# A change to a kernel

A Trainium2 kernel in raw Bass. Each change is traced through the code before it is run; then its result is given, and at the end why.

## The inputs

The reference program's inputs, by name, type and shape:

~~~text
x: float32 [4, 256, 128]
ctx_1024: float32 [4, 256, 128]
mask_Bx1xSxS2_fk1: float32 [4, 1, 256, 256]
mask_Bx1xSxS2_bf1: bool [4, 1, 256, 256]
L0_attn_w_q: float32 [128, 16, 64]
L0_attn_w_k: float32 [128, 16, 64]
L0_attn_w_v: float32 [128, 16, 64]
L0_attn_w_o: float32 [128, 16, 64]
L0_xattn_Wq: float32 [128, 128]
L0_xattn_Wk: float32 [128, 128]
L0_xattn_Wv: float32 [128, 128]
L0_ffn_rhs: float32 [128, 128]
L1_attn_in_proj_w: float32 [512, 128]
L1_attn_conv_w: float32 [256, 1, 4]
L1_attn_conv_b: float32 [256]
L1_attn_x_proj_w: float32 [40, 256]
L1_attn_dt_proj_w: float32 [256, 8]
L1_attn_dt_proj_b: float32 [256]
L1_attn_A_log: float32 [256, 16]
L1_attn_D: float32 [256]
L1_attn_out_proj_w: float32 [128, 256]
L1_attn_conv_b_w: float32 [256, 1, 4]
L1_attn_conv_b_b: float32 [256]
L1_attn_x_proj_b_w: float32 [40, 256]
L1_attn_dt_proj_b_w: float32 [256, 8]
L1_attn_dt_proj_b_b: float32 [256]
L1_attn_A_b_log: float32 [256, 16]
L1_attn_D_b: float32 [256]
L1_xattn_wq: float32 [128, 128]
L1_xattn_bq: float32 [128]
L1_xattn_wk: float32 [128, 128]
L1_xattn_bk: float32 [128]
L1_xattn_wv: float32 [128, 128]
L1_xattn_bv: float32 [128]
L1_xattn_wo: float32 [128, 128]
L1_xattn_bo: float32 [128]
L1_ffn_ln_gamma: float32 [128]
L1_ffn_ln_beta: float32 [128]
L1_ffn_fc1_q: int32 [128, 512]
L1_ffn_fc1_scales: float32 [1, 512]
L1_ffn_fc1_bias: float32 [512]
L1_ffn_fc2_q: int32 [512, 128]
L1_ffn_fc2_scales: float32 [4, 128]
L1_ffn_fc2_bias: float32 [128]
L2_attn_Wq: float32 [128, 128]
L2_attn_Wk: float32 [128, 128]
L2_attn_Wv: float32 [128, 128]
L2_attn_Wg: float32 [128, 128]
L2_attn_Wgk1: float32 [128, 16]
L2_attn_Wgk2: float32 [16, 128]
L2_attn_bgk2: float32 [128]
L2_attn_gamma: float32 [128]
L2_attn_beta: float32 [128]
L2_attn_Wout: float32 [128, 128]
L2_xattn_Wsym: float32 [1, 64]
L2_xattn_Wq: float32 [192, 128]
L2_xattn_bq: float32 [128]
L2_xattn_Wk: float32 [192, 128]
L2_xattn_bk: float32 [128]
L2_xattn_Wv: float32 [192, 128]
L2_xattn_bv: float32 [128]
L2_xattn_Wo: float32 [128, 128]
L2_xattn_bo: float32 [128]
L2_xattn_distance_scale: float32 [1]
L2_xattn_parity_strength: float32 [1]
L2_xattn_localization_length: float32 [1]
L2_ffn_router_w: float32 [8, 128]
L2_ffn_w_gate: float32 [8, 176, 128]
L2_ffn_w_up: float32 [8, 176, 128]
L2_ffn_w_down: float32 [8, 128, 176]
L3_attn_wq: float32 [128, 128]
L3_attn_bq: float32 [128]
L3_attn_wk: float32 [128, 128]
L3_attn_bk: float32 [128]
L3_attn_wv: float32 [128, 128]
L3_attn_bv: float32 [128]
L3_attn_wo: float32 [128, 128]
L3_attn_bo: float32 [128]
L3_attn_rot_cos: float32 [512, 4]
L3_attn_rot_sin: float32 [512, 4]
L3_xattn_Wq: float32 [128, 128]
L3_xattn_Wkv: float32 [16, 128]
L3_xattn_Wc: float32 [128, 128]
L3_ffn_wqkv: float32 [2, 128, 1536]
L3_ffn_q_scale: float32 [2, 64]
L3_ffn_k_scale: float32 [2, 64]
L3_ffn_wo: float32 [2, 512, 128]
L3_ffn_ln_g: float32 [2, 128]
L3_ffn_ln_b: float32 [2, 128]
L3_ffn_w1: float32 [2, 128, 682]
L3_ffn_b1: float32 [2, 682]
L3_ffn_w2: float32 [2, 341, 128]
L3_ffn_b2: float32 [2, 128]
~~~

## The kernel

This version passes the check below. Parts that the changes do not touch are left out, as marked.

~~~python
import math
from contextlib import ExitStack
import numpy as np
import concourse.bass as bass
from concourse import mybir
F32 = mybir.dt.float32
U32 = mybir.dt.uint32
U8 = mybir.dt.uint8
I32 = mybir.dt.int32
ACT = mybir.ActivationFunctionType
ALU = mybir.AluOpType
AX = mybir.AxisListType
P = 128
B = 4
S = 256
T = B * S
# ... lines 17 to 24 left out
        self.nc, self.stack, self.dram, self.fields = nc, stack, dram, fields
# ... lines 26 to 28 left out
        self.bank = [stack.enter_context(nc.psum_tensor(f"bank{i}", [P, HALF], F32)) for i in range(8)]
# ... lines 30 to 37 left out
        return sum(n for g, _, _, n in self.fields.values() if g == group)
    def w(self, name):
        group, at, rows, n = self.fields[name]
        if group == "const":
            return self.const[0:rows, at:at + n]
        assert group == self.group, (group, self.group)
        return self.arena[self.stages.index(group) % 2][0:rows, at:at + n]
# ... lines 45 to 65 left out
        self.eng, self.sem, self.n, self.reg, self.per = eng, sem, 0, None, 0
    def link(self, ins):
        ins.then_inc(self.sem, 1)
        self.n += 1
        if self.reg is None:
            self.eng.wait_ge(self.sem, self.n)
        else:
            self.eng.wait_ge(self.sem, self.reg * self.per + self.n)
# ... lines 74 to 79 left out
def stream(K, tag, jobs, banks=8, dve_first=None, act_last=None, on_pool=None):
# ... lines 81 to 87 left out
        sem = Sems(nc, stack, tag)
        product_done = sem("product_done")
        taken = {"act": sem("taken_by_act"), "dve": sem("taken_by_dve")}
        block = stack.enter_context(nc.Block())
# ... lines 92 to 103 left out
        def _(act):
            for j, (eng, _, _, evacuate) in enumerate(jobs):
                if eng == "act":
                    act.wait_ge(product_done, j + 1)
                    evacuate(K.bank[j % banks]).then_inc(taken["act"], 1)
            if act_last:
                act_last(act)
        if on_pool:
            @block.gpsimd
            def _(pool):
                on_pool(pool)
        @block.vector
        def _(dve):
            K.chain = Chain(dve, sem("dve_own"))
            if dve_first:
                dve_first(dve)
            for j, (eng, _, _, evacuate) in enumerate(jobs):
                if eng == "dve":
                    dve.wait_ge(product_done, j + 1)
                    evacuate(K.bank[j % banks]).then_inc(taken["dve"], 1)
def weights_wait(K, sp, tag):
    i = K.stages.index(tag)
    K.group = tag
# ... lines 127 to 135 left out
        def _(sp):
            weights_wait(K, sp, tag)
def add_and_norm(K, tag, products=None, bias=None, y=None, add=None):
    nc, x = K.nc, K.x
    with ExitStack() as stack:
        sem = Sems(nc, stack, tag)
# ... lines 142 to 145 left out
        rooted, logged, own = sem("rooted"), sem("logged"), sem("dve_own")
        average = K.w("average")
        xh = [x[:, h * HALF:(h + 1) * HALF] for h in range(2)]
        block = stack.enter_context(nc.Block())
# ... lines 150 to 191 left out
def attention(K, tag, H, DH, q, k, v, outT, mask, masked_from, batches=B):
# ... lines 193 to 197 left out
    ident = K.w("ident")
# ... lines 199 to 201 left out
    with ExitStack() as stack:
        sem = Sems(nc, stack, tag)
        def sb(name, shape, dt=F32):
            return stack.enter_context(nc.sbuf_tensor(f"{tag}_{name}", shape, dt))
# ... lines 206 to 211 left out
        recip_done, scaled, turned = sem("recip_done"), sem("scaled"), sem("turned")
        taken = [sem("taken_by_dve"), sem("taken_by_act")]
        pv_done, out_taken = sem("pv_done"), sem("out_taken")
        block = stack.enter_context(nc.Block())
# ... lines 216 to 271 left out
        def _(act):
            def exponentials(i, side):
                act.wait_ge(max_done, 2 * i + side + 1)
                if i >= NB:
                    act.wait_ge(turned, 2 * (i - NB) + 2)
# ... lines 277 to 282 left out
            def take(i):
                act.wait_ge(turned, 2 * i + 2)
                if i >= NT:
                    act.wait_ge(pv_done, i - NT + 1)
                nc.scalar.activation(probsT[:, i % NT, 1], turned_bank[1][:, 0:WIDTH], ACT.Copy).then_inc(taken[1], 1)
# ... lines 288 to 294 left out
        def _(dve):
            nc.vector.tensor_copy(mask_bf[:], mask).then_inc(mask_ready, 1)
# ... lines 297 to 309 left out
            def take(i):
                dve.wait_ge(turned, 2 * i + 1)
                if i >= NT:
                    dve.wait_ge(pv_done, i - NT + 1)
                nc.vector.tensor_copy(probsT[:, i % NT, 0], turned_bank[0][:, 0:WIDTH]).then_inc(taken[0], 1)
            def take_out(i):
                b, g = units[i]
                dve.wait_ge(pv_done, i + 1)
                nc.vector.tensor_copy(outT[:, g, b * S:(b + 1) * S], out_bank[i % 2][:, 0:S]).then_inc(out_taken, 1)
# ... lines 319 to 329 left out
        def _(pool):
            for i in range(NU):
                pool.wait_ge(recip_done, i + 1)
                for sc in range(2):
                    part = probs[:, i % NB, :, columns[sc]]
                    last = nc.gpsimd.tensor_tensor(part, part, rsum[:, i % NB, :, sc:sc + 1].to_broadcast(
                        [P, 2, keys[sc].stop]), ALU.mult)
                last.then_inc(scaled, 1)
BF16 = mybir.dt.bfloat16
H8, DH8, NG8 = 16, 8, 4
# ... lines 340 to 345 left out
    sb = lambda name, shape, dt=F32: K.stack.enter_context(nc.sbuf_tensor(name, shape, dt))
    K.ident_bf, K.minus_rows = sb("ident_bf", [P, P], BF16)[:], sb("minus_rows", [P, 2, P], BF16)
    with nc.Block() as block:
        @block.vector
        def _(dve):
            nc.vector.tensor_copy(K.ident_bf, K.w("ident"))
            nc.vector.tensor_copy(K.minus_rows[:].rearrange("p t c -> p (t c)"), K.w("minus_rows"))
def head_buffers(K):
    sb = lambda name, shape, dt=F32: K.stack.enter_context(K.nc.sbuf_tensor(name, shape, dt))
    K.v_heads = sb("v_heads", [P, 2 * B, NG8, 4, 32])
    K.shiftsT, K.nothing = sb("shiftsT", [P, 2, 2, 2, 64], BF16), sb("nothing", [P, 8])
def clear_head_buffers(K, pool, cleared):
    nc = K.nc
    nc.gpsimd.memset(K.nothing[:], 0.0)
    nc.gpsimd.memset(K.shiftsT[:], 0.0)
    nc.gpsimd.memset(K.v_heads[:], 0.0).then_inc(cleared, 1)
    pool.wait_ge(cleared, 1)
# ... lines 363 to 369 stand in the diff
    SPB = 2 * NG8
    GATHER_AT, SUMS_AT, WARM = SPB + 3, SPB + 5, 4
    with ExitStack() as stack:
        def sb(name, shape, dt=F32):
            return stack.enter_context(nc.sbuf_tensor(f"{tag}_{name}", shape, dt))
        slots = nc.dram_tensor(f"{tag}_slots", (6, DH8, H8, B, 2, S), BF16, kind="Internal").ap()
        parts = [sb("k_parts", [P, 3, T], BF16), sb("q_parts", [P, 3, T], BF16)]
        rest = sb("rest", [P, 2, T])
        rows = sb("rows", [P, 2 * NG8, B, 2, S], BF16)
# ... lines 379 to 388 left out
        sem = Sems(nc, stack, tag)
# ... lines 390 to 392 left out
        stored, rows_in = [sem(f"stored{b}") for b in range(B)], [sem(f"rows_in{b}") for b in range(B)]
# ... lines 394 to 400 left out
        block = stack.enter_context(nc.Block())
# ... lines 402 to 404 left out
        source = (k, q)
# ... lines 406 to 419 left out
        def _(sp):
            for b in range(B):
                if b >= 1:
                    sp.wait_ge(rows_in[b - 1], 16 * 2)
                count = 0
                for part, ready in ((0, rounded), (1, rounded2), (2, split)):
                    for n in (KEYS, QUERIES):
# ... lines 427 to 435 stand in the diff
                                 slots[:, :, 8 * side:8 * side + 8, b].rearrange("s d h n t -> (s d) h (n t)")
                                 ).then_inc(rows_in[b], 16)
        @block.tensor
        def _(pe):
            if masked:
                for at in (1, 3):
                    last = nc.tensor.matmul(shifted_bank[at][:], K.w("ident"), K.x[:, 0:HALF], start=True, stop=True)
# ... lines 443 to 445 left out
                nc.tensor.matmul(out_bank[:], K.w("ident"), K.x[:, 0:HALF], start=True, stop=True)
            def row(n, side, p, c=None):
# ... lines 448 to 543 left out
        def _(act):
# ... lines 545 to 583 left out
            def invert_sums(b):
# ... lines 585 to 589 left out
                nc.scalar.activation(inv[:], inv[:], ACT.Exp, scale=-1.0).then_inc(inverted, 1)
# ... lines 591 to 606 left out
        def _(pool):
# ... lines 608 to 620 left out
            own = 0
            for n in range(NQ):
# ... lines 623 to 631 left out
                pool.wait_ge(pool_own, own + 1)
                nc.gpsimd.tensor_tensor(rest8, peak, part[0], ALU.subtract).then_inc(pool_own, 1)
                pool.wait_ge(pool_own, own + 2)
                nc.gpsimd.tensor_tensor(part[1], rest8, zero, ALU.add).then_inc(pool_own, 1)
                pool.wait_ge(pool_own, own + 3)
# ... lines 637 to 639 left out
        def _(dve):
# ... lines 641 to 664 left out
                last.then_inc(max_done, 1)
            def normalise(b):
                first, last = gathered[:, 0:S], gathered[:, S:2 * S]
                dve.wait_ge(inverted, b + 1)
                nc.vector.scalar_tensor_tensor(out=first, in0=first, scalar=K.w("first_rows"), in1=inv[:],
                                               op0=ALU.mult, op1=ALU.mult)
                nc.vector.scalar_tensor_tensor(out=last, in0=last, scalar=K.w("last_rows"), in1=inv[:],
# ... lines 672 to 680 stand in the diff
                    for side in range(2):
                        maximum(2 * (p + LEAD) + side)
                if p > SUMS_AT and (p - 2 - SUMS_AT) % SPB == 0:
                    normalise((p - 2 - SUMS_AT) // SPB)
            normalise(B - 1)
def halves(ap):
    return [ap[:, h * HALF:(h + 1) * HALF] for h in range(2)]
def copy_job(K, eng, rows, n, pairs, dst):
    def evacuate(bank):
        src = bank[0:rows, 0:n]
# ... lines 691 to 697 left out
def L0_attn(K):
    nc, x = K.nc, K.x
    H, DH = 16, 64
    NG = H // 2
    weights_in(K, "L0_attn")
    with ExitStack() as stack:
        outT = stack.enter_context(nc.sbuf_tensor("L0_attn_outT", [P, NG, T], F32))
        with ExitStack() as inner:
            q, k = (inner.enter_context(nc.sbuf_tensor(f"L0_attn_{n}", [P, NG, T], F32)) for n in "qk")
            v = inner.enter_context(nc.sbuf_tensor("L0_attn_v", [P, 2 * B, H * DH], F32))
            jobs = []
# ... lines 709 to 719 left out
            attention(K, "L0_attn_core", H, DH, q, k, v, outT,
                      mask=K.w("L0_attn.causal").rearrange("p (c m) -> p c m", c=2), masked_from=(0, P))
        add_and_norm(K, "L0_attn_norm", lambda h: [(K.w("L0_attn.wo")[:, g * P:(g + 1) * P],
                                                    outT[:, g, h * HALF:(h + 1) * HALF]) for g in range(NG)])
def L0_xattn(K):
    nc, x, ctx = K.nc, K.x, K.ctx
    weights_in(K, "L0_xattn")
    W = lambda n: K.w("L0_xattn." + n)
    decay = W("decayT").rearrange("p (c s) -> p c s", c=2)
    with ExitStack() as stack:
        def sb(name, shape):
            return stack.enter_context(nc.sbuf_tensor(f"L0_xattn_{name}", shape, F32))
        q, k, v = sb("q", [P, T]), sb("k", [P, T]), sb("v", [P, 2 * B, P])
        turned = sb("turned", [P, 2, 2, HALF])
        kept = sb("kept", [P, B, 2, S])
        with ExitStack() as inner:
            sem = Sems(nc, inner, "L0_xattn_project")
            product_done, turned_done, v_taken = sem("product_done"), sem("turned_done"), sem("v_taken")
            own = sem("dve_own")
# ... lines 739 to 741 left out
            def _(pe):
                for i, (src, w, ws, _, _, _) in enumerate(sides):
                    for h in range(2):
# ... lines 745 to 747 left out
                        last.then_inc(product_done, 1)
                for c4 in range(2):
                    pe.wait_ge(own, 3 * (c4 + 1))
                    for c in range(4):
                        tok = (4 * c4 + c) * P
                        last = nc.tensor.matmul(K.bank[2 * c4][:, c * P:(c + 1) * P], ctx[:, tok:tok + P], W("wv"),
                                                start=True, stop=True)
                    last.then_inc(product_done, 1)
            @block.scalar
            def _(act):
                for c4 in range(2):
                    act.wait_ge(product_done, 4 + c4 + 1)
                    nc.scalar.activation(v[:, 4 * c4:4 * c4 + 4, :], K.bank[2 * c4][:].rearrange(
                        "p (c d) -> p c d", c=4), ACT.Copy).then_inc(v_taken, 1)
# ... lines 762 to 790 left out
def L0_ffn(K):
    nc, x = K.nc, K.x
    weights_in(K, "L0_ffn")
    ident = K.w("ident")
    with ExitStack() as stack:
        def sb(name, shape):
            return stack.enter_context(nc.sbuf_tensor(f"L0_ffn_{name}", shape, F32))
        rows = sb("rows", [P, 2 * B, P])
        ints = sb("ints", [P, 2 * B, P])
        scale = sb("scale", [P, 2 * B])
# ... lines 801 to 812 left out
            own = sem("dve_own")
# ... lines 814 to 846 left out
    ident = K.w("ident")
    W = lambda n: K.w("L1_attn." + n)
    batches = lambda ap: ap.rearrange("p (b s) -> p b s", b=B)
    with ExitStack() as stack:
        def sb(name, shape, scope=stack, dtype=F32):
            return scope.enter_context(nc.sbuf_tensor(f"L1_attn_{name}", shape, dtype))
# ... lines 853 to 857 left out
        rows = [sb(f"rows{d}", [P, T], dtype=BF16) for d in range(2)]
        mirrored = sb("mirrored", [P, T], dtype=BF16)
        select = sb("select", [P, 2 * D_STATE, P], dtype=BF16)
# ... lines 861 to 864 left out
            spare = sb("spare", [P, DC, T], prep)
# ... lines 866 to 884 left out
                    own, convolved = sem("dve_own"), sem("convolved")
# ... lines 886 to 913 left out
                        def _(pool):
                            chain = Chain(pool, sem("pool_own"))
                            chain.link(nc.gpsimd.memset(ones[:], 1.0))
                            for part in (rows[0], rows[1], mirrored):
                                chain.link(nc.gpsimd.memset(part[96:, :], 0.0))
# ... lines 919 to 930 left out
                own, act_own, soft_done, parted = sem("dve_own"), sem("act_own"), sem("soft_done"), sem("parted")
# ... lines 932 to 978 left out
                def _(pool):
                    part_rows(nc.gpsimd, Chain(pool, parted), 0)
                    pool.wait_ge(backward_parted, 1)
                    nc.gpsimd.tensor_copy(batches(mirrored[0:96, :]), batches(rows[1][0:96, :])[:, :, ::-1])
                @block.tensor
                def _(pe):
                    for c in range(DC):
                        pe.wait_ge(added, c + 1)
                        for h in range(2):
                            nc.tensor.matmul(K.bank[4 + 2 * c + h][:], ident, conv[:, c, h * HALF:(h + 1) * HALF],
                                             start=True, stop=False, skip_group_check=True)
# ... lines 990 to 998 left out
                def _(pe):
                    pe.wait_ge(cleared, 1)
                    for j in range(4):
                        last = nc.tensor.matmul(K.bank[4 + j][:], ident, z[:, 0, 0], start=False, stop=True,
                                                skip_group_check=True)
                    last.then_inc(closed, 1)
                @block.vector
                def _(dve):
                    nc.vector.memset(z[:, 0, 0], 0.0).then_inc(cleared, 1)
                    dve.wait_ge(closed, 1)
                    for c in range(DC):
                        for h in range(2):
                            g = gate[:, c, h * HALF:(h + 1) * HALF]
                            nc.vector.tensor_tensor(g, K.bank[4 + 2 * c + h][:], g, ALU.mult)
# ... lines 1013 to 1016 left out
    ident = K.w("ident")
# ... lines 1018 to 1024 left out
        sem = Sems(nc, stack, "L1_attn_scan")
# ... lines 1026 to 1029 left out
        block = stack.enter_context(nc.Block())
# ... lines 1031 to 1146 left out
def head_jobs(K, pairs, bias, dst, scale, eng="dve"):
    jobs = []
# ... lines 1149 to 1167 left out
    W = lambda n: K.w("L1_xattn." + n)
    head_buffers(K)
    with ExitStack() as stack:
        def sb(name, shape, dt=F32):
            return stack.enter_context(nc.sbuf_tensor(f"L1_xattn_{name}", shape, dt))
        q, k, v = sb("q", [P, 1, T]), sb("k", [P, 1, T]), sb("v", [P, 2 * B, P])
        mask, maskT = sb("mask", [P, 2 * B, S]), sb("maskT", [P, 2 * B, S])
        outT = sb("outT", [P, T])
        sem = Sems(nc, stack, "L1_xattn_mask")
# ... lines 1177 to 1179 left out
            def _(sp):
                sp.dma_start(mask[:], K.dram["mask_added"]).then_inc(mask_in, 16)
                sp.dma_start(maskT[:], K.dram["mask_addedT"]).then_inc(mask_in, 16)
                weights_wait(K, sp, "L1_xattn")
# ... lines 1184 to 1197 left out
def norm_core(K, tag, src, dst, scale=None, shift=None):
    nc = K.nc
    with ExitStack() as stack:
        sem = Sems(nc, stack, tag)
# ... lines 1202 to 1204 left out
        var_done, rooted, own, logged = sem("var_done"), sem("rooted"), sem("dve_own"), sem("logged")
        average = K.w("average")
        block = stack.enter_context(nc.Block())
        @block.tensor
        def _(pe):
            for h in range(2):
                nc.tensor.matmul(K.bank[2 + h][:], K.w("centre"), halves(src)[h], start=True, stop=True
                                 ).then_inc(centred, 1)
            for h in range(2):
                pe.wait_ge(squared, h + 1)
                nc.tensor.matmul(K.bank[4 + h][:], average, square[:, h], start=True, stop=True).then_inc(var_done, 1)
# ... lines 1216 to 1228 left out
        def _(dve):
            chain = Chain(dve, own)
            for h in range(2):
                d = halves(dst)[h]
                dve.wait_ge(rooted, h + 1)
                chain.link(nc.vector.tensor_tensor(d, K.bank[2 + h][:], inv_std[:, h], ALU.mult))
                if scale is not None:
                    nc.vector.tensor_scalar(d, d, scale, shift, ALU.mult, ALU.add)
# ... lines 1237 to 1241 left out
    W = lambda n: K.w("L1_ffn." + n)
    with ExitStack() as stack:
        def sb(name, shape, dt=F32):
            return stack.enter_context(nc.sbuf_tensor(f"L1_ffn_{name}", shape, dt))
# ... lines 1246 to 1253 left out
            def _(sp):
                sp.dma_start(w1q[:], K.dram["fc1_q"]).then_inc(in_, 16)
                sp.dma_start(w2q[:], K.dram["fc2_q"]).then_inc(in_, 16)
            @block.vector
            def _(dve):
                chain = Chain(dve, own)
                dve.wait_ge(in_, 32)
                nc.vector.tensor_scalar(w1[:], w1q[:], 128.0, None, ALU.subtract)
                nc.vector.scalar_tensor_tensor(out=w2[:], in0=w2q[:], scalar=128.0, in1=W("fc2_scales"),
                                               op0=ALU.subtract, op1=ALU.mult)
        norm_core(K, "L1_ffn_pre", x, n, W("ln_gamma"), W("ln_beta"))
        jobs = []
# ... lines 1266 to 1280 left out
    W = lambda n: K.w("L2_attn." + n)
    RANK = 16
    with ExitStack() as stack:
        def sb(name, shape):
            return stack.enter_context(nc.sbuf_tensor(f"L2_attn_{name}", shape, F32))
# ... lines 1286 to 1297 left out
            own, act_own, soft_done, logged, decayed = (sem(n) for n in ("dve_own", "act_own", "soft_done", "logged",
                                                                         "decayed"))
            block = inner.enter_context(nc.Block())
            @block.scalar
            def _(act):
                chain = Chain(act, act_own)
                chain.link(nc.scalar.activation(o[:], gate[:], ACT.Abs))
                chain.link(nc.scalar.activation(o[:], o[:], ACT.Exp, scale=-1.0))
                nc.scalar.activation(o[:], o[:], ACT.Ln, bias=1.0).then_inc(soft_done, 1)
                act.wait_ge(logged, 1)
                nc.scalar.activation(gate[:], gate[:], ACT.Exp, scale=1 / 16.0).then_inc(decayed, 1)
            @block.vector
            def _(dve):
                dve.wait_ge(soft_done, 1)
                nc.vector.scalar_tensor_tensor(out=gate[:], in0=gate[:], scalar=0.0, in1=o[:], op0=ALU.min,
                                               op1=ALU.subtract).then_inc(logged, 1)
                dve.wait_ge(decayed, 1)
                nc.vector.memset(gate[:].rearrange("p (b s) -> p b s", b=B)[:, :, 0:1], 0.0)
# ... lines 1316 to 1363 left out
            def _(dve):
                nc.vector.tensor_tensor(o[:], o[:], outgate[:], ALU.mult)
# ... lines 1366 to 1368 left out
    W = lambda n: K.w("L2_xattn." + n)
    with ExitStack() as stack:
        def sb(name, shape, dt=F32):
            return stack.enter_context(nc.sbuf_tensor(f"L2_xattn_{name}", shape, dt))
        q, k, v = sb("q", [P, 1, T]), sb("k", [P, 1, T]), sb("v", [P, 2 * B, P])
        outT = sb("outT", [P, T])
        mask, keep = sb("mask", [P, 2 * B, S]), sb("keep", [P, 2 * B, S], U8)
        maskT, keepT = sb("maskT", [P, 2 * B, S]), sb("keepT", [P, 2 * B, S], U8)
        bias, near = sb("bias", [P, 2, S]), sb("near", [P, 1])
        sym = sb("sym", [P, 2 * S])
        sem = Sems(nc, stack, "L2_xattn_mask")
        mask_in, near_done, own, sym_done = sem("mask_in"), sem("near_done"), sem("dve_own"), sem("sym_done")
        with nc.Block() as block:
            @block.sync
            def _(sp):
                sp.dma_start(keep[:], K.dram["mask_kept"]).then_inc(mask_in, 16)
                sp.dma_start(keepT[:], K.dram["mask_keptT"]).then_inc(mask_in, 16)
                weights_wait(K, sp, "L2_xattn")
        with nc.Block() as block:
            @block.scalar
            def _(act):
                nc.scalar.activation(near[:], W("localization_length"), ACT.Exp, scale=-1.0).then_inc(near_done, 1)
            @block.vector
            def _(dve):
                nc.vector.tensor_scalar(sym[:], W("odd"), W("wsym"), None, ALU.mult)
# ... lines 1394 to 1420 left out
def L2_ffn(K):
    nc, x = K.nc, K.x
    weights_in(K, "L2_ffn")
    W = lambda n: K.w("L2_ffn." + n)
    E, M = 8, 8 * 176 // P
    ident = K.w("ident")
    with ExitStack() as stack:
        def sb(name, shape, dt=F32):
            return stack.enter_context(nc.sbuf_tensor(f"L2_ffn_{name}", shape, dt))
        probs, top = sb("probs", [P, 2 * B, E]), sb("top", [P, 2 * B, E])
        place, placef = sb("place", [P, 2 * B, E], U32), sb("placef", [P, 2 * B, E])
# ... lines 1432 to 1441 left out
            own, shifted, exp_done, cleared = sem("dve_own"), sem("shifted"), sem("exp_done"), sem("cleared")
            block = inner.enter_context(nc.Block())
            @block.scalar
            def _(act):
                act.wait_ge(shifted, 1)
                nc.scalar.activation(probs[:], probs[:], ACT.Exp).then_inc(exp_done, 1)
# ... lines 1448 to 1482 left out
            def _(pool):
                nc.gpsimd.memset(parts[:], 0.0).then_inc(cleared, 1)
                nc.gpsimd.tensor_copy(spread[:], W("spread"))
        stream(K, "L2_ffn_turn", [
            ("dve", 96, [(c * P, P, [(parts[:, 4 * c4 + c].rearrange("p r e -> p (r e)"), K.ident_bf)])
                         for c in range(4)],
             lambda bank, c4=c4: nc.vector.tensor_copy(halves(partsT)[c4], bank[0:96, :])) for c4 in range(2)])
        with ExitStack() as inner:
            sem = Sems(nc, inner, "L2_ffn_experts")
            up_done, silu_done, own, hidden_done, down_done = (sem(n) for n in (
# ... lines 1493 to 1517 left out
            def _(act):
                for j in range(len(items)):
                    act.wait_ge(up_done, j + 1)
                    if j >= 2:
                        act.wait_ge(hidden_done, j - 1)
                    nc.scalar.activation(silu[:, j % 2], K.bank[3 * (j % 2)][:], ACT.Silu).then_inc(silu_done, 1)
            @block.vector
            def _(dve):
                chain = Chain(dve, own)
                for j in range(len(items)):
                    dve.wait_ge(silu_done, j + 1)
                    if j >= 2:
                        dve.wait_ge(down_done, j - 1)
                    hj = hidden[:, j % 2]
# ... lines 1532 to 1638 stand in the diff
    weights_in(K, "L3_xattn")
    W = lambda n: K.w("L3_xattn." + n)
    ident = K.w("ident")
    KV = P + DH8
    with ExitStack() as stack:
        def sb(name, shape, dt=F32):
            return stack.enter_context(nc.sbuf_tensor(f"L3_xattn_{name}", shape, dt))
        q, k, v = sb("q", [P, 1, T]), sb("k", [P, 1, T]), sb("v", [P, 2 * B, P])
        outT = sb("outT", [P, T])
        with ExitStack() as prep:
            def sbp(name, shape, dt=F32):
                return prep.enter_context(nc.sbuf_tensor(f"L3_xattn_{name}", shape, dt))
            probe, kv = sbp("probe", [P, T]), sbp("kv", [P, 2 * B, KV])
            top, place, placef = sbp("top", [P, 2 * B, 8]), sbp("place", [P, 2 * B, 8], U32), sbp("placef", [P, 2 * B])
            scores = sbp("scores", [P, 2 * B, S])
            pick, pickT = sbp("pick", [P, 2 * B, S]), sbp("pickT", [P, 2 * B, S])
            jobs = [copy_job(K, "act", P, HALF, [(W("wq"), halves(x)[h])], halves(probe)[h]) for h in range(2)]
# ... lines 1656 to 1665 left out
            with ExitStack() as inner:
                own = Sems(nc, inner, "L3_xattn_pick")("own")
# ... lines 1668 to 1704 left out
        def _(dve):
            nc.vector.tensor_copy(dst[0:hp], K.x[0:hp])
        @block.gpsimd
        def _(pool):
            nc.gpsimd.memset(db[hp:, :, 0:1], 0.0)
            nc.gpsimd.tensor_copy(db[hp:, :, 1:], xb[hp:, :, 0:S - 1])
def add_to_x(K, tag, products, bias=None):
# ... lines 1712 to 1717 left out
def L3_ffn(K, layer):
# ... lines 1719 to 1721 left out
    NG = H // 2
    HM = 3
    weights_in(K, tag)
    W = lambda n: K.w(f"{tag}.{n}")
    with ExitStack() as stack:
        def sb(name, shape, scope=stack):
            return scope.enter_context(nc.sbuf_tensor(f"{tag}_{name}", shape, F32))
# ... lines 1729 to 1732 left out
                def _(dve):
                    nc.vector.tensor_copy(K.x0[:], x[:])
        shifted = sb("shifted", [P, T])
        outT = sb("outT", [P, NG, T])
        shift_tokens(K, tag + "_shift", shifted)
        with ExitStack() as attn:
            q, k = sb("q", [P, NG, T], attn), sb("k", [P, NG, T], attn)
            v = sb("v", [P, 2 * B, H * DH], attn)
            with ExitStack() as inner:
                sem = Sems(nc, inner, tag + "_qk")
                product_done, squared, norm_done, rooted = (sem(n) for n in ("product_done", "squared", "norm_done",
                                                                             "rooted"))
                own, turned, summed, finished = sem("dve_own"), sem("turned"), sem("summed"), sem("finished")
                bounded, logged = sem("bounded"), sem("logged")
                v_done, v_taken = sem("v_done"), sem("v_taken")
# ... lines 1748 to 1768 left out
                        nc.tensor.matmul(K.bank[6 + p % 2][:], shifted[:, p * P:(p + 1) * P], W("wv"),
                                         start=True, stop=True).then_inc(v_done, 1)
# ... lines 1771 to 1834 left out
                def _(pool):
                    for j in range(len(items)):
                        pool.wait_ge(turned, j + 1)
                        nc.gpsimd.tensor_tensor(part[:, j % 4, 0], part[:, j % 4, 0], part[:, j % 4, 1], ALU.add
                                                ).then_inc(summed, 1)
# ... lines 1840 to 1845 left out
        with ExitStack() as ff:
# ... lines 1847 to 1849 left out
            stream(K, tag + "_gates", [
                ("act", P, [(0, HALF, [(w1(HM + m), halves(shifted)[h])])],
                 lambda bank, m=m, h=h: nc.scalar.activation(gelu[:, m, at(h)], bank[:], ACT.Gelu,
                                                             bias=W("b1")[:, HM + m:HM + m + 1]))
# ... lines 1854 to 1867 left out
def decoder(nc, dram, fields, stages):
    with ExitStack() as stack:
        K = Core(nc, stack, dram, fields, stages)
        io = stack.enter_context(nc.semaphore("io"))
        Sems.start(nc)
        with nc.Block() as block:
            @block.sync
            def _(sp):
                sp.dma_start(K.x[:], dram["x"]).then_inc(io, 16)
                K.prefetch(sp, 0)
                sp.dma_start(K.const[:], dram["pack_const"]).then_inc(io, 16)
                sp.wait_ge(io, 32)
# ... lines 1880 to 1882 left out
        with nc.Block() as block:
            @block.sync
            def _(sp):
                sp.dma_start(dram["out"], K.x[:]).then_inc(io, 16)
                sp.wait_ge(io, 48)
def constants():
    f = np.float32
    row, col = np.arange(P)[:, None], np.arange(S)[None, :]
# ... lines 1891 to 1901 left out
    half_idx = np.arange(0, 64, 2, dtype=f)
    inv_freq = f(1.0) / f(10000.0) ** (half_idx / f(64))
    t = np.arange(S, dtype=f)
    freqs = (t[:, None] * inv_freq[None, :]).astype(np.float64)
    base = (half_idx + f(0.4 * 64)) / f(1.4 * 64)
    scale = base[None, :] ** ((t - S // 2) / f(32.0))[:, None]
    sign = np.repeat(np.array([-1, 1], f), 32)
    for side, sc in (("q", scale), ("k", f(1.0) / scale)):
        for n, fn, sg in (("cos", np.cos, 1), ("sin", np.sin, sign)):
# ... lines 1911 to 1921 stand in the diff
    base = (np.arange(0, P, 2, dtype=f) + f(0.4 * P)) / f(1.4 * P)
    pos = np.arange(S, dtype=f)
    scale = base[None, :] ** (pos[:, None] / f(512.0))
    freqs = f(1.0) / f(10000.0) ** (np.arange(half, dtype=f) / f(half))
    angle = (pos[:, None] * freqs[None, :]).astype(np.float64)
    sign = np.tile(np.array([-1, 1], f), half)[:, None]
    c = {}
    for side, sc in (("q", scale), ("k", f(1.0) / scale)):
# ... lines 1930 to 1940 left out
def parameters(i):
# ... lines 1942 to 1944 left out
    row, col = np.arange(P)[:, None], np.arange(S)[None, :]
# ... lines 1946 to 1968 left out
    column = lambda a: a.reshape(-1, 1)
    rows = lambda a: np.broadcast_to(a.reshape(1, -1), (P, a.size))
# ... lines 1971 to 1992 left out
    for n in ("distance_scale", "parity_strength", "localization_length"):
        p["L2_xattn." + n] = rows(i["L2_xattn_" + n])
    for n in ("gate", "up"):
        p["L2_ffn.w_" + n] = i["L2_ffn_w_" + n].reshape(-1, P).T
    p["L2_ffn.w_down"] = chunks(i["L2_ffn_w_down"].transpose(0, 2, 1).reshape(-1, P))
    p["L2_ffn.router"] = i["L2_ffn_router_w"].T
    p["L2_ffn.expert"] = np.broadcast_to(np.arange(8, dtype=np.float32), (P, 8))
    p["L2_ffn.spread"] = np.repeat(np.tile(np.eye(32, 8, dtype=np.float32), (3, 1)), 176, 1)
    pair = np.arange(P) ^ 1
# ... lines 2002 to 2017 stand in the diff
    wkv = i["L3_xattn_Wkv"].T
    p["L3_xattn.wkv"] = np.concatenate([np.repeat(wkv[:, :DH8], H8, 1), wkv[:, DH8:]], 1)
    p["L3_xattn.wc"] = i["L3_xattn_Wc"].T
    p["L3_xattn.position"] = np.broadcast_to(np.arange(S, dtype=np.float32), (P, S))
    for l in range(2):
        g, wqkv = f"L3_ffn{l}.", i["L3_ffn_wqkv"][l]
        other = np.arange(1024) ^ 32
        p[g + "wqk"], p[g + "wqk_swapped"], p[g + "wv"] = wqkv[:, :1024], wqkv[:, other], wqkv[:, 1024:]
# ... lines 2026 to 2032 left out
        wide = lambda a: np.concatenate([a, np.zeros((a.shape[0], 3 * P - hid), a.dtype)], 1)
# ... lines 2034 to 2054 left out
        at = sum(b.shape[1] for b in packs[group])
# ... lines 2056 to 2079 left out
~~~

## The check

Each version is built for the chip and then run in the instruction-level simulator with its race detector on. The run must end, and the outputs must be finite and agree with the reference within bounds. A version can fail by a data race, a semaphore race, a deadlock, NaN or inf, wrong values, a read of memory that it has not written, or a refusal by the build. The simulator fills memory that was never written with NaN and refuses most reads of bytes that still belong to an earlier tile.

## Change 1, to the kernel above

~~~diff
--- before.py
+++ after.py
@@ -363,7 +363,7 @@
     for j in range(NG8):
         at = DH8 * ((j + 2) % NG8)
         nc.gpsimd.memset(K.v_heads[:, :, j, :, at:at + DH8], 1.0)
-def attention8(K, tag, q, k, v, out, mask=None, maskT=None, by_feature=False):
+def attention8(K, tag, q, k, v, out, mask=None, maskT=None, regrouped=False):
     nc = K.nc
     masked = mask is not None
     NP, NQ, LEAD = 2 * NG8 * B, NG8 * B, 6
@@ -427,9 +427,16 @@
                         sp.wait_ge(ready, 2 * b + n + 1)
                         src = parts[n][:, part, tokens(b)]
                         for at in (SLOTS_K, SLOTS_Q)[n][part]:
-                            dst = slots[at, :, :, b, n].rearrange("s d h t -> (d h) s t")
-                            sp.dma_start(dst, src.unsqueeze(1).to_broadcast([P, dst.shape[1], S])).then_inc(stored[b], 16)
-                            count += 1
+                            if regrouped:
+                                for slot in range(6)[at]:
+                                    sp.dma_start(slots[slot, :, :, b, n].rearrange("d h t -> h d t"), src
+                                                 ).then_inc(stored[b], 16)
+                                    count += 1
+                            else:
+                                dst = slots[at, :, :, b, n].rearrange("s d h t -> (d h) s t")
+                                sp.dma_start(dst, src.unsqueeze(1).to_broadcast([P, dst.shape[1], S])
+                                             ).then_inc(stored[b], 16)
+                                count += 1
                 sp.wait_ge(stored[b], 16 * count)
                 for side in range(2):
                     sp.dma_start(rows[side_rows(side), :, b].rearrange("p h n t -> p h (n t)"),
@@ -672,9 +679,9 @@
                                                op0=ALU.mult, op1=ALU.mult).then_inc(scaled, 1)
                 dve.wait_ge(scaled, b + 1)
                 dst = out[:, tokens(b)]
-                if by_feature:
-                    dst = dst.rearrange("p (r f) -> p f r", f=16)
-                    first, last = (ap.rearrange("p (f r) -> p f r", f=16) for ap in (first, last))
+                if regrouped:
+                    dst = dst.rearrange("p (r fq f4) -> p f4 fq r", fq=4, f4=4)
+                    first, last = (ap.rearrange("p (f4 fq r) -> p f4 fq r", fq=4, f4=4) for ap in (first, last))
                 nc.vector.tensor_tensor(dst, first, last, ALU.add).then_inc(out_done, 1)
             for p in range(-LEAD, NP):
                 if p + LEAD < NP:
@@ -1532,107 +1539,128 @@
                     chain.link(nc.vector.tensor_tensor(hj, silu[:, j % 2], K.bank[3 * (j % 2) + 1][:], ALU.mult))
                     nc.vector.tensor_tensor(hj, hj, K.bank[3 * (j % 2) + 2][:], ALU.mult).then_inc(hidden_done, 1)
         add_and_norm(K, "L2_ffn_norm", y=[K.bank[6 + h][:] for h in range(2)])
-def regroup(K, tag, sources, wide, compact, slots):
+def regroup(K, q, k, v):
     nc = K.nc
-    xj = K.x[:].rearrange("p (bg j r) -> p j bg r", j=4, r=16)
-    jobs = [(n, f) for n in "qkv" for f in range(16)]
+    W = lambda n: K.w("L3_attn." + n)
+    order = "vkq"
+    x_of = K.x[:].rearrange("p (bn j r) -> p j bn r", j=4, r=16)
+    scale = 1 / math.sqrt(DH8)
     with ExitStack() as stack:
-        sem = Sems(nc, stack, tag)
-        product_done, taken = sem("product_done"), [sem("taken_by_act"), sem("taken_by_dve")]
-        stored, compacted = {n: sem("stored_" + n) for n in "qkv"}, sem("compacted")
+        sb = lambda n, shape: stack.enter_context(nc.sbuf_tensor(f"L3_attn_{n}", shape, F32))
+        turned_w = {n: sb("turned_w" + n, [P, P]) for n in "qk"}
+        turned_b = {n: sb("turned_b" + n, [P, 4]) for n in "qk"}
+        spare, spare_b = sb("spare", [P, P]), sb("spare_b", [P, 4])
+        sin_row, sin_col = sb("sin_row", [P, P]), sb("sin_col", [P, 1])
+        packed = {n: sb("packed_" + n, [P, B, 4, 4, 16]) for n in order}
+        vT = sb("vT", [P, T])
+        heads = {"q": q, "k": k, "v": vT}
+        weight = {"q": turned_w["q"][:], "k": turned_w["k"][:], "v": W("wv")}
+        bias = {"q": turned_b["q"][:], "k": turned_b["k"][:], "v": W("bv")}
+        sem = Sems(nc, stack, "L3_attn_regroup")
+        own, turned = sem("dve_own"), sem("weights_turned")
+        product_done, packed_act, packed_dve = sem("product_done"), sem("packed_by_act"), sem("packed_by_dve")
+        select_done, heads_act, heads_dve = sem("select_done"), sem("heads_by_act"), sem("heads_by_dve")
+        v_done = sem("v_done")
         block = stack.enter_context(nc.Block())
-        def placed(i):
-            n, f = jobs[i]
-            return wide[n][:].rearrange("p n (b f r) -> p n b f r", b=B, f=16)[:, :, :, f, :]
-        def source(i):
-            return K.bank[i % 8][:, 0:S].rearrange("p (b n r) -> p n b r", b=B, n=4)
+        def pack_source(n, fq):
+            return K.bank[2 * order.index(n) + fq // 2][:, fq % 2 * S:(fq % 2 + 1) * S].rearrange(
+                "p (g r) -> p g r", r=16)
+        def pack_target(n, fq):
+            return packed[n][:, :, :, fq].rearrange("p b n r -> p (b n) r")
+        select_bank = {"k": K.bank[6:8], "q": K.bank[0:2], "v": K.bank[2:4]}
+        def head_source(n, half):
+            return select_bank[n][half][:].rearrange("p (f b t) -> p f b t", f=2, b=B)
+        def head_target(n, half):
+            return heads[n][:].rearrange("p (b f t) -> p f b t", b=B, f=4)[:, 2 * half:2 * half + 2]
         @block.tensor
         def _(pe):
-            for i, (n, f) in enumerate(jobs):
-                if i >= 8:
-                    pe.wait_ge(taken[i % 2], (i - 8) // 2 + 1)
-                for j in range(4):
-                    last = nc.tensor.matmul(K.bank[i % 8][32 * j:32 * j + 32, 0:S],
-                                            sources[n][0][:, f * 32:(f + 1) * 32], xj[:, j], start=True, stop=True)
-                last.then_inc(product_done, 1)
+            for n in order:
+                if n != "v":
+                    pe.wait_ge(turned, 1 + "kq".index(n))
+                for fq in range(4):
+                    bank = K.bank[2 * order.index(n) + fq // 2]
+                    for j in range(4):
+                        last = nc.tensor.matmul(bank[32 * j:32 * j + 32, fq % 2 * S:(fq % 2 + 1) * S],
+                                                weight[n][:, 32 * fq:32 * fq + 32], x_of[:, j], start=True, stop=True)
+                    last.then_inc(product_done, 1)
+            for n, by_act, by_dve in (("k", 6, 2), ("q", 8, 4), ("v", 4, 0)):
+                pe.wait_ge(packed_act, by_act)
+                if by_dve:
+                    pe.wait_ge(packed_dve, by_dve)
+                for f4 in range(4):
+                    for g in range(4):
+                        last = nc.tensor.matmul(
+                            select_bank[n][f4 // 2][32 * g:32 * g + 32, f4 % 2 * S:(f4 % 2 + 1) * S],
+                            W("select")[:, 32 * f4:32 * f4 + 32], packed[n][:, :, g].rearrange("p b f r -> p b (f r)"),
+                            start=True, stop=True)
+                    if f4 % 2 == 1:
+                        last.then_inc(select_done, 1)
+            pe.wait_ge(heads_act, 3)
+            pe.wait_ge(heads_dve, 3)
+            for c in range(2 * B):
+                last = nc.tensor.matmul(K.bank[4 + c // 4][:, c % 4 * P:(c % 4 + 1) * P], vT[:, c * P:(c + 1) * P],
+                                        K.w("ident"), start=True, stop=True)
+                if c % 4 == 3:
+                    last.then_inc(v_done, 1)
         @block.scalar
         def _(act):
-            for i in range(0, len(jobs), 2):
-                n, f = jobs[i]
-                act.wait_ge(product_done, i + 1)
-                nc.scalar.activation(placed(i), source(i), ACT.Identity, bias=sources[n][1][:, f:f + 1]
-                                     ).then_inc(taken[0], 1)
+            def pack(n, fq):
+                act.wait_ge(product_done, 4 * order.index(n) + (fq | 1) + 1)
+                nc.scalar.activation(pack_target(n, fq), pack_source(n, fq), ACT.Identity,
+                                     bias=bias[n][:, fq:fq + 1]).then_inc(packed_act, 1)
+            for fq in range(4):
+                pack("v", fq)
+            for n in "kq":
+                for fq in range(2):
+                    pack(n, fq)
+            for i, n in enumerate("kqv"):
+                act.wait_ge(select_done, 2 * i + 1)
+                nc.scalar.activation(head_target(n, 0), head_source(n, 0), ACT.Copy).then_inc(heads_act, 1)
+            act.wait_ge(v_done, 1)
+            nc.scalar.activation(v[:, 0:4, :], K.bank[4][:].rearrange("p (c d) -> p c d", c=4), ACT.Copy)
         @block.vector
         def _(dve):
-            for i in range(1, len(jobs), 2):
-                n, f = jobs[i]
-                dve.wait_ge(product_done, i + 1)
-                nc.vector.tensor_scalar(placed(i), source(i), sources[n][1][:, f:f + 1], None, ALU.add
-                                        ).then_inc(taken[1], 1)
-        @block.sync
-        def _(sp):
-            for at, n in enumerate("qkv"):
-                for side in range(2):
-                    sp.wait_ge(taken[side], 8 * (at + 1))
-                for j in range(4):
-                    sp.dma_start(slots[n].rearrange("(n j) d t -> j d n t", j=4)[j],
-                                 wide[n][32 * j:32 * j + DH8, :, :]).then_inc(stored[n], 16)
-            for n in "qkv":
-                sp.wait_ge(stored[n], 16 * 4)
-                sp.dma_start(compact[n], slots[n].rearrange("h d t -> (h d) t" if n == "v" else "h d t -> d h t")
-                             ).then_inc(compacted, 16)
-            sp.wait_ge(compacted, 16 * 3)
+            chain = Chain(dve, own)
+            by_16 = lambda ap: ap.unsqueeze(1).to_broadcast([P, 16, DH8])
+            nc.vector.tensor_tensor(sin_col[:], W("sin_col"), W("sign_col"), ALU.mult)
+            chain.link(nc.vector.tensor_tensor(sin_row[:], W("sin_row"), W("sign_row"), ALU.mult))
+            for n in "kq":
+                w, b = turned_w[n], turned_b[n]
+                nc.vector.tensor_tensor(spare[:], W(f"w{n}_swapped"), sin_row[:], ALU.mult)
+                nc.vector.tensor_tensor(w[:], W(f"w{n}"), W("cos_row"), ALU.mult)
+                chain.link(nc.vector.tensor_scalar(spare_b[:], W(f"b{n}_swapped"), sin_col[:], None, ALU.mult))
+                last = nc.vector.scalar_tensor_tensor(out=b[:], in0=W(f"b{n}"), scalar=W("cos_col"), in1=spare_b[:],
+                                                      op0=ALU.mult, op1=ALU.add)
+                if n == "q":
+                    chain.link(last)
+                    last = nc.vector.tensor_scalar(b[:], b[:], scale, None, ALU.mult)
+                    chain.link(nc.vector.tensor_tensor(w[:], w[:], spare[:], ALU.add))
+                    nc.vector.tensor_scalar(w[:], w[:], scale, None, ALU.mult).then_inc(turned, 1)
+                else:
+                    nc.vector.tensor_tensor(w[:], w[:], spare[:], ALU.add).then_inc(turned, 1)
+                    dve.wait_ge(turned, 1)
+            dve.wait_ge(turned, 2)
+            for n in "kq":
+                for fq in (2, 3):
+                    dve.wait_ge(product_done, 4 * order.index(n) + (fq | 1) + 1)
+                    nc.vector.tensor_scalar(pack_target(n, fq), pack_source(n, fq), bias[n][:, fq:fq + 1], None,
+                                            ALU.add).then_inc(packed_dve, 1)
+            for i, n in enumerate("kqv"):
+                dve.wait_ge(select_done, 2 * i + 2)
+                nc.vector.tensor_copy(head_target(n, 1), head_source(n, 1)).then_inc(heads_dve, 1)
+            dve.wait_ge(v_done, 2)
+            nc.vector.tensor_copy(v[:, 4:8, :], K.bank[5][:].rearrange("p (c d) -> p c d", c=4))
 def L3_attn(K):
-    nc, x = K.nc, K.x
+    nc = K.nc
     weights_in(K, "L3_attn")
     W = lambda n: K.w("L3_attn." + n)
-    ident = K.w("ident")
     with ExitStack() as stack:
         def sb(name, shape):
             return stack.enter_context(nc.sbuf_tensor(f"L3_attn_{name}", shape, F32))
         outT, v = sb("outT", [P, T]), sb("v", [P, 2 * B, P])
         q, k = sb("q", [P, T]), sb("k", [P, T])
-        with ExitStack() as prep:
-            sbp = lambda n, shape: prep.enter_context(nc.sbuf_tensor(f"L3_attn_{n}", shape, F32))
-            wide = {n: sbp("wide_" + n, [P, NG8, T]) for n in "qkv"}
-            vT = sbp("vT", [P, T])
-            wr = {n: sbp("w" + n, [P, NG8 * P]) for n in "qk"}
-            br = {n: sbp("b" + n, [P, 16]) for n in "qk"}
-            spare, spare_b = sbp("spare", [P, NG8 * P]), sbp("spare_b", [P, 16])
-            sin_row, sin_col = sbp("sin_row", [P, 32]), sbp("sin_col", [P, 1])
-            with ExitStack() as inner:
-                own = Sems(nc, inner, "L3_attn_rotate")("own")
-                block = inner.enter_context(nc.Block())
-                @block.vector
-                def _(dve):
-                    chain = Chain(dve, own)
-                    chain.link(nc.vector.tensor_tensor(sin_row[:], W("sin_row"), W("sign_row"), ALU.mult))
-                    chain.link(nc.vector.tensor_tensor(sin_col[:], W("sin_col"), W("sign_col"), ALU.mult))
-                    for n in "qk":
-                        scale = 1 / math.sqrt(DH8)
-                        g32 = lambda ap: ap.rearrange("p (g d) -> p g d", d=32)
-                        wide16 = lambda ap: ap.unsqueeze(1).to_broadcast([P, 16, 32])
-                        chain.link(nc.vector.tensor_tensor(g32(spare[:]), g32(W(f"w{n}_swapped")), wide16(sin_row[:]),
-                                                           ALU.mult))
-                        chain.link(nc.vector.tensor_tensor(g32(wr[n][:]), g32(W(f"w{n}")), wide16(W("cos_row")), ALU.mult))
-                        chain.link(nc.vector.tensor_tensor(wr[n][:], wr[n][:], spare[:], ALU.add))
-                        if n == "q":
-                            chain.link(nc.vector.tensor_scalar(wr[n][:], wr[n][:], scale, None, ALU.mult))
-                        chain.link(nc.vector.tensor_scalar(spare_b[:], W(f"b{n}_swapped"), sin_col[:], None, ALU.mult))
-                        chain.link(nc.vector.scalar_tensor_tensor(out=br[n][:], in0=W(f"b{n}"), scalar=W("cos_col"),
-                                                                  in1=spare_b[:], op0=ALU.mult, op1=ALU.add))
-                        if n == "q":
-                            chain.link(nc.vector.tensor_scalar(br[n][:], br[n][:], scale, None, ALU.mult))
-            slots = {n: nc.dram_tensor(f"L3_attn_{n}_heads", (H8, DH8, T), F32, kind="Internal").ap() for n in "qkv"}
-            regroup(K, "L3_attn_regroup", {"q": (wr["q"], br["q"]), "k": (wr["k"], br["k"]), "v": (W("wv"), W("bv"))},
-                    wide, {"q": q[:], "k": k[:], "v": vT[:]}, slots)
-            stream(K, "L3_attn_vturn", [
-                (("act", "dve")[c4], P, [(c * P, P, [(vT[:, (4 * c4 + c) * P:(4 * c4 + c + 1) * P], ident)])
-                                         for c in range(4)],
-                 lambda bank, c4=c4: (nc.scalar.copy if c4 == 0 else nc.vector.tensor_copy)(
-                     v[:, 4 * c4:4 * c4 + 4, :], bank[:].rearrange("p (c d) -> p c d", c=4)))
-                for c4 in range(2)])
-        attention8(K, "L3_attn_core", q, k, v, outT, by_feature=True)
+        regroup(K, q, k, v)
+        attention8(K, "L3_attn_core", q, k, v, outT, regrouped=True)
         add_and_norm(K, "L3_attn_norm", lambda h: [(W("wo"), halves(outT)[h])], bias=W("bo"))
 def L3_xattn(K):
     nc, x, ctx = K.nc, K.x, K.ctx
@@ -1911,11 +1939,6 @@
             one = np.concatenate([fn(freqs).astype(f) * sc] * 2, 1) * sg
             c[f"{n}_l{side}"] = np.tile(one.astype(f), (1, 2)).T
     return c
-def padded_heads(w):
-    k = w.shape[0]
-    wide = np.zeros((k, NG8, 4, 32), w.dtype)
-    wide[:, :, :, :DH8] = w.reshape(k, NG8, 4, DH8)
-    return wide.reshape(k, NG8 * P)
 def retention_constants():
     f = np.float32
     half = P // 2
@@ -2002,16 +2025,19 @@
     angles = {n: i["L3_attn_rot_" + n][S] for n in ("cos", "sin")}
     for n in "qkv":
         w, b = i["L3_attn_w" + n].T, i["L3_attn_b" + n][None]
-        regrouped = lambda b: np.tile(padded_heads(b).reshape(16, 32), (1, 4)).T
-        p["L3_attn.w" + n], p["L3_attn.b" + n] = padded_heads(w), regrouped(b)
+        by_group = lambda b: np.tile(b.reshape(4, 32), (1, 4)).T
+        p["L3_attn.w" + n], p["L3_attn.b" + n] = w, by_group(b)
         if n != "v":
-            p[f"L3_attn.w{n}_swapped"], p[f"L3_attn.b{n}_swapped"] = padded_heads(w[:, pair]), regrouped(b[:, pair])
+            p[f"L3_attn.w{n}_swapped"], p[f"L3_attn.b{n}_swapped"] = w[:, pair], by_group(b[:, pair])
     for n, a in angles.items():
-        row = np.zeros(32, np.float32)
-        row[0:DH8] = np.repeat(a, 2)
-        p[f"L3_attn.{n}_row"], p[f"L3_attn.{n}_col"] = rows(row), column(np.tile(row, 4))
-    sign = np.tile(np.array([-1, 1], np.float32), 16)
-    p["L3_attn.sign_row"], p["L3_attn.sign_col"] = rows(sign), column(np.tile(sign, 4))
+        row = np.tile(np.repeat(a, 2), 16)
+        p[f"L3_attn.{n}_row"], p[f"L3_attn.{n}_col"] = rows(row), column(row)
+    sign = np.tile(np.array([-1, 1], np.float32), 64)
+    p["L3_attn.sign_row"], p["L3_attn.sign_col"] = rows(sign), column(sign)
+    place = np.arange(P)
+    p["L3_attn.select"] = np.concatenate([np.where(
+        (place[:, None] // 32 * 8 + place[:, None] % 8 == np.arange(32)) & (place[:, None] % 32 // 8 == f4), 1, 0
+        ).astype(np.float32) for f4 in range(4)], 1)
     p["L3_attn.wo"], p["L3_attn.bo"] = i["L3_attn_wo"].T, column(i["L3_attn_bo"])
     p["L3_xattn.wq"] = i["L3_xattn_Wq"].T
     p["L3_xattn.wq_by_depth"] = i["L3_xattn_Wq"].T[:, by_depth]
~~~

### Trace

1. Hunks in order.
 - `attention8` signature: `by_feature` becomes `regrouped`.
 - `attention8` SP stores: one DMA per slot into `slots`, on `stored[b]`, with `count`.
 - `normalise`: the access patterns of the final add become four-dimensional.
 - `regroup`: rewritten with no DMA; all 8 banks, ten semaphores, new SBUF tiles `packed`, `turned_w`, `turned_b`, `vT`.
 - `L3_attn`: the rotate block, wide buffers and `L3_attn_vturn` stream go.
 - `padded_heads` is removed; the parameters of `L3_attn` become 128 wide, and `select` is new.

2. Who writes the new fields? `row = np.tile(np.repeat(a, 2), 16)`: 4 angles give 8 values and then 128. `rows(row)` is [P,128] and `column(row)` is [128,1]. `by_group(b)` is [4,32], tiled to [4,128], transposed to [128,4], so entry [p, fq] is b[32 fq + p % 32]. `select` is four 128x32 blocks, so [128,128]. The reads `sin_row`, `wk` and `bias[n][:, fq:fq+1]` match those shapes. The lambda `by_16` is never called. Uses of `padded_heads` in omitted lines cannot be seen; every printed use goes in this diff.

3. DVE weight turning. Is a value read before it is complete? `sin_col` is unlinked, and the linked `sin_row` behind it waits own 1. VectorE is strict FIFO per the Trainium skill's TensorE page, and `normalise` has the same form: two writes, one increment on the second, a wait, then reads of both.
 - n="k": `spare` and `w` are written, then `spare_b` is linked (own 2). Both b and `w + spare` read after that wait. The add raises `turned` to 1, and DVE waits for it before overwriting `spare`.
 - n="q": `spare`, `w`, then `spare_b` linked (own 3); b is linked (own 4); b times scale; `w + spare` linked (own 5); w times scale raises `turned` to 2.
 Each dependent read has a wait. `last` receives only one increment. PE waits `turned` 1 for k and 2 for q, and ACT reads the bias behind `product_done`, hence behind PE's wait. DVE waits 2 itself before using the biases.

4. Projection. `x_of[:, j]` is [P,16,16], 256 moving columns; the output is partitions 32j..32j+31, 256 columns. Banks: v 0 and 1, k 2 and 3, q 4 and 5. Does the second half's `start=True` spoil the first? The Trainium skill's PSUM page says it clears bits over the bank and written quadrants, not data, and nothing accumulates here.

5. Can an evacuation meet PE in one bank? `pack` waits `4 * index + (fq | 1) + 1`: v fq 0 and 1 wait 2; v fq 2 waits 4; k fq 0 waits 6; k fq 2 waits 8; q fq 3 waits 12. Both halves of the bank are always complete. ACT reads banks 0, 1, 2, 4; DVE reads 3 and 5, so the two readers do not share one.

6. Bank reuse by the select matmuls.
 - k goes to 6 and 7 behind act 6, dve 2: that covers four v packs and two k packs on ACT, two k packs on DVE.
 - q goes to 0 and 1 behind act 8, dve 4; the v packs that read them are among the 8.
 - v goes to 2 and 3; its own wait is only act 4, but PE has already passed act 8 and dve 4, so the k packs are done.
 - The transposes go to 4 and 5; q packs were covered by act 8 and dve 4.
 `select_done` runs 1,2 (k), 3,4 (q), 5,6 (v). ACT waits 1, 3, 5 for the first bank and DVE 2, 4, 6 for the second, while PE is in the other bank. The increment falls at f4 1 and 3, after g=3, and matmuls complete in order. This suspicion of a conflict closes.

7. Deadlock? ACT's v packs need only product_done 4, which needs no `turned`. DVE raises `turned` to 2 with no outside wait. PE then reaches 12 products, ACT 8 packs, DVE 4 packs. The selects release ACT and DVE to heads 3 each, then `v_done` 1 and 2. No cycle.

8. Values. Feature column c = 32 fq + 8 f4 + d lands on partition 32j + 8 f4 + d. `packed[:, b, n, fq, r]` receives bank column (b n) r, where token = 64n + 16j + r in the batch. The select of f4 sends p = 32j + 8 f4 + d to m = 8j + d, at 32n: partition 8(4n + j) + d = 8h + d. That is (h d), and the old q and k were (d h), as "h d t -> d h t" shows. Is the consumer adapted? The store uses `slots[slot, :, :, b, n].rearrange("d h t -> h d t")`, whose element order (h, d, t) matches 128 partitions of `src`. The order of d and h in the slots is therefore the former one.

9. Position order. The moving operand [P,4,64] is b, then (fq r). `head_source` is f, b, t, and `head_target` puts it at b*256 + f4*64 + fq*16 + r. For half 1, f4 2 and 3 go to f 2:4. All three tensors share that order, and L3_attn passes no mask, so a permuted key order does not matter. `normalise` reads "p (f4 fq r)" and writes "p (r fq f4)", that is r*16 + 4 fq + f4 = r*16 + f, the old placement.

10. Legality. Does the [16,8,256] to [128,256] DMA build? The removed code paired `compact[n]` [128,T] with an [8,16,T] view, so equal counts suffice in that passing call. Runs are 512 bytes. The slowest dims 16 and 128 share 16 engines. `range(6)[at]` needs a Python slice; the old "s d h t" pattern shows that `at` keeps a dimension, though its definition is omitted. `count` rises once per DMA, so `16 * count` is exact. The final add has three free dims; the Trainium skill's DVE operand page names three 3-D patterns for this layout, and the partition is separate, so it fits.

11. Transposes: `vT[:, c*P:(c+1)*P]` against the identity gives token rows. PE waits heads_act 3 and heads_dve 3, so both halves of `vT` exist. ACT copies chunks 0 to 3 after v_done 1, DVE 4 to 7 after 2. Space shrinks: three 16 KiB wide tiles give way to three 4 KiB ones.

12. The riskiest new access is the reuse of banks 2 and 3 by v's select, closed by PE's earlier wait for act 8 and dve 4. The layout change from (d h) to (h d) closes on the store's rearrangement. What remains are omitted lines, the slot definitions and other reads of q and k. The forecast is a pass.

Verdict before the run: it passes the check (chance of passing: 83 in 100).

### Result

The version passed the check. It also gave the right result on a Trainium2 chip.

## Why change 1 passed

A near version failed with a data race:

~~~text
PsumBankConflict: PSUM bank conflict (core 0): Activation READ(bank0) and the earlier PE WRITE(bank0) both use PSUM bank 0, partitions 0-31, and nothing orders them: the earlier instruction is PE instruction #2812 and engine Activation is only synchronized with PE instructions through #2811.
Prior Instruction I-10427 :  PE Matmult out=[dt.float32@bank0_set+256:[[512, 32], [1, 256]]] in=[dt.float32@x_set:[[1024, 128], [64, 16], [1, 16]], dt.float32@weights1_set+560:[[4237, 128], [1, 32]]] start_tensor_calc=True stop_tensor_calc=True tile_size=(128, 32) tile_position=(0, 0) 
[cut]
~~~

From that version to this one:

~~~diff
--- before.py
+++ after.py
@@ -1606,5 +1606,5 @@
         def _(act):
             def pack(n, fq):
-                act.wait_ge(product_done, 4 * order.index(n) + fq + 1)
+                act.wait_ge(product_done, 4 * order.index(n) + (fq | 1) + 1)
                 nc.scalar.activation(pack_target(n, fq), pack_source(n, fq), ACT.Identity,
                                      bias=bias[n][:, fq:fq + 1]).then_inc(packed_act, 1)
@@ -1643,5 +1643,5 @@
             for n in "kq":
                 for fq in (2, 3):
-                    dve.wait_ge(product_done, 4 * order.index(n) + fq + 1)
+                    dve.wait_ge(product_done, 4 * order.index(n) + (fq | 1) + 1)
                     nc.vector.tensor_scalar(pack_target(n, fq), pack_source(n, fq), bias[n][:, fq:fq + 1], None,
                                             ALU.add).then_inc(packed_dve, 1)
~~~

The tightest spot is the packing of two 256-column products into one PSUM bank. In `regroup`, fq 0 and 1 of one operand share `K.bank[2 * order.index(n) + fq // 2]`, and each raises `product_done` once. A reader of the first half that starts on that half's own count reads the bank while PE writes the other half.

The line that keeps it right is `4 * order.index(n) + (fq | 1) + 1`: for v, fq 0 waits 2 instead of 1, and fq 2 waits 4 instead of 3. On DVE, k fq 2 waits 8 instead of 7 and q fq 2 waits 12 instead of 11.

The near version waited `fq + 1`. Its message names Activation reading bank 0 and a PE write at `bank0_set+256`, with the `weights1_set+560` operand at tile position (0, 0). That is the second half, fq 1, j 0, of the first operand v; the reader is likely `pack("v", 0)`, synchronised one PE instruction short, through #2811.

The rule is in the Trainium skill's PSUM page: two engines must not use one bank and quadrant at once, disjoint columns included; the message applies it. Later reuse of banks 0 to 5 is held by `packed_act` and `packed_dve`, whose counts cover every earlier reader.

The trace in hindsight. The forecast was right. Step 5 decided it: it recounted `(fq | 1) + 1` and found both halves of each bank complete before any read, which is exactly what the near version lacked. Step 6 closed the reuse with the act and dve counts. One count is false: step 1 gives ten semaphores, but `regroup` makes nine (`own`, `turned`, `product_done`, `packed_act`, `packed_dve`, `select_done`, `heads_act`, `heads_dve`, `v_done`); nothing later rests on that number. Step 10 rested on the left-out definition of the slot lists and on a DMA whose two sides differ in shape; the pass settles both doubts for the simulator, and the separate chip run gave the right result. The left-out reads of q and k, named in step 12, are settled likewise by the matching values.

To carry over. When two products share a PSUM bank and each raises the semaphore, check that a reader of the first half waits for the count of the second, or that PE waits for that reader before it writes the second half, since disjoint columns of one bank and quadrant still collide.
